# A change to a kernel

A Trainium2 kernel in raw Bass. Each change is traced through the code before it is run; then its result is given, and at the end why.

## The inputs

From the reference program:

~~~python
kernel_name = 'mk_seq_postln_d1_jaxref_r8_9eb48a'
~~~

The reference program's inputs, by name, type and shape:

~~~text
L0_attn_hidden_states: float32 [16, 256, 256]
L0_attn_qkv_w: float32 [6144, 256]
L0_attn_out_w: float32 [256, 2048]
L0_attn_gate_w: float32 [2048, 256]
L0_attn_norm_w: float32 [2048]
L0_ffn_gate_w: float32 [256, 64]
L0_ffn_bias: float32 [64]
L0_ffn_w_gate: float32 [64, 256, 96]
L0_ffn_w_up: float32 [64, 256, 96]
L0_ffn_w_down: float32 [64, 96, 256]
L0_ffn_ws_gate: float32 [256, 96]
L0_ffn_ws_up: float32 [256, 96]
L0_ffn_ws_down: float32 [96, 256]
~~~

## The kernel

This version passes the check below. Parts that the changes do not touch are left out, as marked.

~~~python
import concourse.bass as bass
from concourse import mybir
from contextlib import ExitStack
F32 = mybir.dt.float32
F16 = mybir.dt.float16
U32 = mybir.dt.uint32
ALU = mybir.AluOpType
ACT = mybir.ActivationFunctionType
P = 128
SEQS, T, HID = 16, 256, 256
TOK = SEQS * T
HEADS, HD = 32, 64
INNER = HEADS * HD
QH = 4
# ... lines 15 to 17 left out
NC = HID // P
QW, GW, OW = NC * 3 * 256, NC * 256, 2 * HID
PREP = QW + GW + OW
W_SCALE = 1024.0
EPS = 1e-5
EXP, TOPK, GROUPS, TOPG, FF = 64, 6, 8, 4, 96
CAP = 2 * ((2 * 128) * TOPK // EXP)
# ... lines 25 to 38 stand in the diff
FINALS = TOK // P // FIN
FACT = 4
UNIT_EARLY = 3
UEV = 4
UNITS_AHEAD = 12
FIRST_PAIRS = 12
# ... lines 45 to 50 left out
    n = PARTS if quad < EARLY else 2
    return [(i * (PARTS * PART // n), (i + 1) * (PARTS * PART // n)) for i in range(n)]
# ... lines 53 to 58 stand in the diff
def wait_apart(eng, passed, *waits):
    for sem, v in waits:
        wait(eng, sem, v)
    eng.sem_inc(passed, 1)
class Chain:
    def __init__(self, eng, sem, before, passed=None):
        self.eng, self.sem, self.before, self.n, self.passed = eng, sem, before, 0, passed
    def link(self, instruction):
        self.n += 1
        instruction.then_inc(self.sem, 1)
    def ready(self):
        if self.passed is None:
            self.eng.wait_ge(self.sem, self.before + self.n)
# ... lines 72 to 78 stand in the diff
    x_t = x.rearrange("(b t p) n -> b p t n", t=NT, p=P)
# ... lines 80 to 86 stand in the diff
        def sb(name, shape, dt=F32):
            return ctx.enter_context(nc.sbuf_tensor(f"sb_{name}", shape, dt))
        def sem(name):
            return ctx.enter_context(nc.semaphore(name))
# ... lines 91 to 102 left out
        qh = [sb(f"qh{i}", [P, 2, T], F16) for i in range(2)]
        ql = [sb(f"ql{i}", [P, 2, T], F16) for i in range(2)]
        kh = [sb(f"kh{i}", [P, 2, T], F16) for i in range(2)]
        kl = [sb(f"kl{i}", [P, 2, T], F16) for i in range(2)]
# ... lines 107 to 110 left out
        S = sb("S", [P, QH, T + P])
# ... lines 112 to 119 left out
        whole_S = [S, Shl[:, :, :].rearrange("p w n -> p (w n)").bitcast(F32).rearrange("p (h n) -> p h n", h=QH)]
# ... lines 121 to 134 left out
        wsh = in_xr[:, 0:NC * 2 * FF].rearrange("p (c n) -> p c n", c=NC)
# ... lines 136 to 141 left out
        wsd = sb("wsd", [FF, HID])
        b2 = sb("b2", [P, NT, EXP])
        ident = sb("ident", [P, P])
        triu = sb("triu", [P, T], F16)
# ... lines 146 to 161 left out
        cumb = sb("cumb", [EXP, T + CAP])
        carry = sb("carry", [EXP, 1])
        vals = sb("vals", [EXP, CAP])
        found = sb("found", [EXP, CAP], U32)
# ... lines 166 to 195 stand in the diff
        in_w, in_d = 8, NQ * QH * T // PAIR_W
        ring = [W32[:, r * PAIR_W:(r + 1) * PAIR_W] for r in range(in_w)]
        ring += [D1[:, r * PAIR_W:(r + 1) * PAIR_W] for r in range(in_d)]
        ring += [Wo32[:, r * PAIR_W:(r + 1) * PAIR_W] for r in range(RING - in_w - in_d)]
        ring_gu = [s[:, 0:4 * NC * FF].rearrange("p (e c n) -> p e c n", e=2, c=NC) for s in ring]
        ring_d = [s[0:FF, 4 * NC * FF:PAIR_W].rearrange("p (e n) -> p e n", e=2) for s in ring]
# ... lines 202 to 204 left out
        units += [W[:, late + j * 2 * NC * T:late + (j + 1) * 2 * NC * T] for j in range(SEQS - 1 - UNIT_EARLY)]
        units = [u.rearrange("p (w c n) -> p w c n", w=2, c=NC) for u in units] + [x1hl[:, :, :, :]]
        us, uu = q32, k32
# ... lines 208 to 220 stand in the diff
        s_init = sem("s_init")
        s_tri = sem("s_tri")
# ... lines 223 to 261 left out
        s_ugu, s_uact, s_ush = sem("s_ugu"), sem("s_uact"), sem("s_ush")
# ... lines 263 to 265 left out
        s_find = sem("s_find")
        s_rows = sem("s_rows")
# ... lines 268 to 282 stand in the diff
        s_fv, s_frs, s_nm, s_fo, s_out = sem("s_fv"), sem("s_frs"), sem("s_nm"), sem("s_fo"), sem("s_out")
        block = ctx.enter_context(nc.Block())
        HALF = [(0, 64), (64, 128)]
# ... lines 286 to 292 stand in the diff
        def sequences(eng, step):
            for q in range(NQ):
                step(0, q)
            with eng.Fori(1, SEQS) as b:
# ... lines 297 to 309 left out
        def _(sp):
# ... lines 311 to 314 left out
            def load_decays(Q):
                wait(sp, s_decay[Q % 2], 16 * (Q // 2))
# ... lines 317 to 322 left out
            load_weights(1)
            load_decays(0)
# ... lines 325 to 331 stand in the diff
            for Q in range(3, NQ):
                load_weights(Q)
                load_decays(Q)
                if Q == NQ // 2:
                    for dst, src in small:
                        sp.dma_start(dst, src).then_inc(s_const, 16)
            sp.wait_ge(s_init, 1)
            sp.dma_start(sums[UNITS_AHEAD * T:TOK, :].rearrange("(p r) m -> p r m", p=P),
                         zeros[:, :].unsqueeze(1).broadcast_to([P, (TOK - UNITS_AHEAD * T) // P, HID])).then_inc(s_zero, 16)
            for i, done in enumerate((s_rows, s_x1r, s_x1s)):
                at = REGIONS * TOK + i * P
                sp.dma_start(sums[at:at + P, :], zeros[:, :]).then_inc(done, 16)
# ... lines 344 to 346 left out
            def store_x1(b):
                sp.wait_ge(s_x1, b)
                sp.dma_start(x1_t[bass.ds(b - 1, 1)].rearrange("o p t n -> (o p) t n"), xr[:, :, 0:HID]).then_inc(s_x1r, 16)
# ... lines 350 to 365 left out
            load_tokens(SEQS)
# ... lines 367 to 374 stand in the diff
                load_unit(j)
            sp.wait_ge(s_g, STEPS)
            for j in range(UNIT_EARLY, SEQS - 1):
# ... lines 378 to 381 left out
            for r in range(in_w, FIRST_PAIRS):
                load_pair(r, r)
# ... lines 384 to 399 stand in the diff
        @block.tensor
        def _(pe):
            def group(dst, terms, **kw):
                for i, (a, m) in enumerate(terms):
# ... lines 404 to 406 left out
            def tokens(b, part, c, t0, n):
                at = (b % 2) * (NC * T) + (c * T + t0)
# ... lines 409 to 420 left out
            def project_q(b, q, g):
# ... lines 422 to 424 left out
                wait(pe, s_ve, g)
                transposed(b, q, pA, lambda c: c * 256).then_inc(s_q, 1)
            def project_k(b, q, g):
                weights_split(b, q, 1)
                wait(pe, s_ge, g)
                transposed(b, q, pB, lambda c: PART + c * 256).then_inc(s_k, 1)
# ... lines 431 to 438 left out
            def project_gate(b, q, g):
                weights_split(b, q, 3)
                pe.wait_ge(s_ke, g + 1)
                transposed(b, q, pB, lambda c: 3 * PART + c * 256).then_inc(s_g, 1)
# ... lines 443 to 516 left out
            def unit_gate_up(j):
# ... lines 518 to 526 left out
                if j < UNITS_AHEAD:
                    wait(pe, s_uact, j - 1)
                    bank = pGU[j % 2]
                else:
                    pe.wait_ge(s_uev, j)
                    bank = pO
# ... lines 533 to 603 left out
            for b in range(SEQS + 1):
# ... lines 605 to 669 stand in the diff
                    unit_down(DOWN_AT[p])
        @block.scalar
        def _(act):
            def split_weights(Q, parts=range(PARTS + 1)):
# ... lines 674 to 676 left out
                for n, (a, z_) in enumerate(split_ranges(Q)):
# ... lines 678 to 681 left out
                    nc.scalar.activation(Wv[:, 0, Q, a:z_], stage[:, i, a:z_], ACT.Copy, scale=W_SCALE).then_inc(s_wh, 1)
# ... lines 683 to 692 left out
            def act_q(q, g):
                act.wait_ge(s_q, g + 1)
                wait(act, s_ql, g)
                wait(act, s_S, 2 * (g - 1))
                bank = pA[:, :].rearrange("p (u n) -> p u n", u=2)
                nc.scalar.activation(q32[:, :, :], bank, ACT.Silu, scale=1 / W_SCALE)
                nc.scalar.activation(qh[q % 2][:, :, :], bank, ACT.Silu, scale=1 / W_SCALE).then_inc(s_qe, 1)
            def act_k(q, g):
                act.wait_ge(s_k, g + 1)
                wait(act, s_kl, g)
                bank = pB[:, :].rearrange("p (u n) -> p u n", u=2)
                nc.scalar.activation(k32[:, :, :], bank, ACT.Silu, scale=1 / W_SCALE)
                nc.scalar.activation(kh[q % 2][:, :, :], bank, ACT.Silu, scale=1 / W_SCALE).then_inc(s_ke, 1)
            def act_v(q, g):
                act.wait_ge(s_v, g + 1)
                if isinstance(g, int) and g <= WHOLE:
                    wait(act, s_C, g - 1)
# ... lines 710 to 713 left out
                nc.scalar.activation(values_at(g)[:, :, :].rearrange("p t n -> p (t n)"), pA[:, :], ACT.Silu,
                                     scale=1 / W_SCALE).then_inc(s_ve, 1)
# ... lines 716 to 721 left out
            def high_S(h, i):
# ... lines 723 to 726 left out
                a, z_ = HALVES[i]
# ... lines 728 to 740 left out
            def unit_inner(j):
                act.wait_ge(s_ugu, j + 1)
                wait(act, s_udn, j - 1)
                bank = pGU[j % 2] if j < UNITS_AHEAD else pO
# ... lines 745 to 780 left out
            def evacuate_router(b):
                act.wait_ge(s_r, b)
                nc.scalar.activation(th[:, :, :].rearrange("p t n -> p (t n)"), pC[:, 0:NT * EXP], ACT.Tanh,
                                     scale=0.5).then_inc(s_th, 1)
            def step(b, q):
# ... lines 786 to 826 left out
                if isinstance(b, int) and b == 0 and q == NQ - 1:
                    act.wait_ge(s_const, 16 * 8)
                    nc.scalar.activation(wshh[:, :, :], wsh, ACT.Copy, scale=W_SCALE).then_inc(s_wshh, 1)
# ... lines 830 to 841 left out
            nc.scalar.activation(xh[:, 0:NC * T], xs[:, :], ACT.Copy).then_inc(s_xh, 1)
            split_weights(0)
# ... lines 844 to 870 stand in the diff
                    unit_keep(DOWN_AT[p])
            for c in range(FINALS):
                act.wait_ge(s_nm, c + 1)
                for k in range(FIN):
                    last = nc.scalar.activation(fin[c][:, 1, k, :], fin[c][:, 0, k, :], ACT.Identity,
                                                scale=frs[:, c % FACT, k:k + 1], bias=nmr[:, c % FACT, k:k + 1])
# ... lines 877 to 880 left out
        def _(dve):
            def split_weights(Q, parts=range(PARTS + 1)):
                i = Q % 2
                for n, (a, z_) in enumerate(split_ranges(Q)):
# ... lines 885 to 887 left out
                    nc.vector.scalar_tensor_tensor(Wv[:, 1, Q, a:z_], stage[:, i, a:z_], W_SCALE, Wv[:, 0, Q, a:z_],
                                                   ALU.mult, ALU.subtract).then_inc(s_wl, 1)
# ... lines 890 to 899 left out
            def gate(q, h):
                dve.wait_ge(s_C, h + 1)
                dve.wait_ge(s_ge, h + 1)
                wait(dve, s_yl, h)
                nc.vector.scalar_tensor_tensor(y32[:, :], gt[q % 2][:, :], 1.0, pC[:, :], ALU.add, ALU.mult).then_inc(s_y, 1)
# ... lines 905 to 907 left out
            def low_q(q, g):
                dve.wait_ge(s_qe, g + 1)
                nc.vector.tensor_tensor(ql[q % 2][:, :, :], q32[:, :, :], qh[q % 2][:, :, :], ALU.subtract).then_inc(s_ql, 1)
            def low_k(q, g):
                dve.wait_ge(s_ke, g + 1)
                nc.vector.tensor_tensor(kl[q % 2][:, :, :], k32[:, :, :], kh[q % 2][:, :, :], ALU.subtract).then_inc(s_kl, 1)
            def decayed(b, q, h, part):
# ... lines 915 to 923 left out
                a, z_ = HALVES[part]
# ... lines 925 to 947 left out
            def statistics(b):
                chain = Chain(dve, s_ln1, LN1_LINKS * (b - 1), s_dve_passed)
# ... lines 950 to 967 left out
                route["chain"].link(nc.vector.scalar_tensor_tensor(scb[:, :, :], th[:, :, :], 0.5, b2[:, :, :], ALU.mult, ALU.add))
# ... lines 969 to 977 left out
                route["chain"].link(nc.vector.tensor_tensor(gs[:, :, 0:GROUPS], best[:, :, :, 0], best[:, :, :, 1], ALU.add))
# ... lines 979 to 993 left out
                route["chain"].link(nc.vector.tensor_tensor(uns[:, :, :], grep[:, :, 0:GROUPS], gs[:, :, 0:GROUPS], ALU.is_equal))
# ... lines 995 to 998 left out
                route["chain"].link(nc.vector.scalar_tensor_tensor(out3[0], dropped, NEG, out3[1], ALU.mult, ALU.add))
# ... lines 1000 to 1015 left out
            def weigh_selected(b):
                dve.wait_ge(s_mask, b)
                dve.wait_ge(s_sc01, b)
                for t in range(NT):
                    last = nc.vector.scalar_tensor_tensor(wsel[:, t, :], mask[:, t, :], 1.0, sc[:, t, :], ALU.mult, ALU.mult,
                                                          accum_out=wsum[:, t:t + 1])
# ... lines 1022 to 1032 left out
            def unit_product(j):
                dve.wait_ge(s_uact, j + 1)
                nc.vector.tensor_tensor(us[0:FF, j % 2, :], us[0:FF, j % 2, :], uu[0:FF, j % 2, :], ALU.mult).then_inc(s_ush, 1)
# ... lines 1036 to 1060 left out
            def step(b, q):
# ... lines 1062 to 1150 left out
                if isinstance(b, int) and b == 0 and q == NQ - 1:
                    dve.wait_ge(s_decay[q % 2], 16 * (q // 2 + 1))
                    dve.wait_ge(s_wshh, 1)
# ... lines 1154 to 1160 stand in the diff
            for a, value in ((ones[:, :], 1.0), (gs[:, :, :], NEG), (first[:, :], 0.0), (ids[:, :], 4 * FAR)):
                nc.vector.memset(a, value)
# ... lines 1163 to 1166 left out
            dve.wait_ge(s_nwin, 16)
            nc.vector.tensor_scalar(nw[:, :], nw[:, :], W_SCALE, None, ALU.mult).then_inc(s_nw, 1)
# ... lines 1169 to 1215 stand in the diff
                if c < FINALS:
                    dve.wait_ge(s_fl[c], 16)
                    if c >= UNITS_AHEAD:
                        dve.wait_ge(s_fp, c - UNITS_AHEAD + 1)
                    nc.vector.tensor_tensor(fin[c][:, 0, :, :], fin[c][:, 0, :, :], fin[c][:, 1, :, :], ALU.add).then_inc(s_fadd, 1)
# ... lines 1221 to 1228 left out
                if c >= 2:
                    i = (c - 2) % FACT
                    dve.wait_ge(s_frs, c - 1)
                    nc.vector.scalar_tensor_tensor(nmr[:, i, :], fmv[:, i, :, 0], -1.0, frs[:, i, :],
                                                   ALU.mult, ALU.mult).then_inc(s_nm, 1)
                if 1 <= c <= FINALS:
                    dve.wait_ge(s_fag, c)
                    nc.vector.tensor_scalar(vv[:, :], fmv[:, (c - 1) % FACT, :, 1], EPS, None, ALU.add).then_inc(s_fv, 1)
# ... lines 1237 to 1242 left out
        def _(pool):
            def split_tokens(b):
                at = (b % 2) * (NC * T)
# ... lines 1246 to 1249 left out
                nc.gpsimd.tensor_copy(xh[:, bass.ds(at, NC * T)], xs[:, :]).then_inc(s_xh, 1)
                pool.wait_ge(s_xh, b + 1)
                nc.gpsimd.tensor_tensor(xl[:, bass.ds(at, NC * T)], xs[:, :], xh[:, bass.ds(at, NC * T)], ALU.subtract).then_inc(s_x, 1)
            def add_squares(b, q, h):
# ... lines 1254 to 1256 left out
                else:
                    pool.wait_ge(s_sq, h + 1)
                    wait(pool, s_acc, h)
                    nc.gpsimd.tensor_tensor(acc[:, :], acc[:, :], sq[:, :], ALU.add).then_inc(s_acc, 1)
                if q == NQ - 1:
                    pool.wait_ge(s_acc, h + 1)
                    nc.gpsimd.tensor_tensor(acc[:, 0:T], acc[:, 0:T], acc[:, T:2 * T], ALU.add).then_inc(s_fold, 1)
            def unit_product(j):
                pool.wait_ge(s_uact, j + 1)
                nc.gpsimd.tensor_tensor(us[0:FF, j % 2, :], us[0:FF, j % 2, :], uu[0:FF, j % 2, :], ALU.mult).then_inc(s_ush, 1)
            def step(b, q):
# ... lines 1268 to 1279 left out
                if last_b and q == 0:
                    unit_product(0)
                    unit_product(1)
# ... lines 1283 to 1289 stand in the diff
            nc.gpsimd.memset(mhalf[:, :], -0.5).then_inc(s_mhalf, 1)
            nc.gpsimd.iota(vals[:, :], [[1, CAP]], base=1, channel_multiplier=0, allow_small_or_imprecise_dtypes=True).then_inc(s_mhalf, 1)
            sequences(pool, step)
            def gather(p):
                r = p % XRING
                wait(pool, s_mh, p + 1 - XRING)
# ... lines 1296 to 1301 stand in the diff
                                             wo[:, p % OUTBUF, :], None, compute_op=ALU.add).then_inc(s_sc[p % 2], 16)
            pool.wait_ge(s_idx, 1)
# ... lines 1304 to 1316 stand in the diff
                if UNITS_AHEAD <= c < FINALS:
                    pool.wait_ge(s_fl[c], 16)
                    pool.wait_ge(s_uev, SEQS)
                    nc.gpsimd.tensor_tensor(fin[c][:, 1, :, :], fin[c][:, 1, :, :], late_sh[c - UNITS_AHEAD], ALU.add).then_inc(s_fp, 1)
# ... lines 1321 to 1324 left out
def kernel(**inputs):
# ... lines 1326 to 1333 left out
    slope = ((1.0 / 2.0 ** (8.0 / HEADS)) ** (np.arange(HEADS, dtype=np.float32) + np.float32(1.0))).astype(np.float32)
    slope = (slope * np.float32(1.0 - 0 / (32 - 1 + 1e-05) + 1e-05)).astype(np.float32)
    dist = np.arange(T)[None, :] - np.arange(P)[:, None]
    decay = np.where(dist >= 0, np.exp(-slope.astype(np.float64)[:, None, None] * np.maximum(dist, 0)), 0.0).astype(np.float32)
# ... lines 1338 to 1349 stand in the diff
        "x": x,
        "xT": x.T,
        "wprep": np.concatenate([qkv, gate, wout], axis=2),
# ... lines 1353 to 1357 left out
        "bias2": np.broadcast_to(a["L0_ffn_bias"][None, None, :], (P, NT, EXP)),
        "w_shared": by_chunk(np.concatenate([a["L0_ffn_ws_gate"], a["L0_ffn_ws_up"]], axis=1)),
        "w_shared_down": a["L0_ffn_ws_down"],
# ... lines 1361 to 1367 stand in the diff
    aps = {k: nc.dram_tensor(k, v.shape, mybir.dt.from_np(v.dtype), kind="ExternalInput").ap() for k, v in arrays.items()}
    out = nc.dram_tensor("out", (TOK, HID), F32, kind="ExternalOutput").ap()
# ... lines 1370 to 1372 left out
~~~

## The check

Each version is built for the chip and then run in the instruction-level simulator with its race detector on. The run must end, and the outputs must be finite and agree with the reference within bounds. A version can fail by a data race, a semaphore race, a deadlock, NaN or inf, wrong values, a read of memory that it has not written, or a refusal by the build. The simulator fills memory that was never written with NaN and refuses most reads of bytes that still belong to an earlier tile. The race detector takes semaphore waits and drains, with what follows from them, as order. Queue order serves between TensorE's matmuls and transposes, except in the row-tile case below; on another engine it does not order a compute instruction's write after an earlier compute instruction's read, whatever the distance. It also counts as data races, when nothing orders them, two engines on one PSUM bank and 32-partition quadrant, reads included; two matmuls from different row tiles of one tiling mode into one bank and quadrant; and two Pool instructions in which different Q7 cores both read or both write the same 16 partitions, the cores being counted from each operand's start partition. A wait on an engine's compute instruction covers its earlier compute instructions. Most reads of SBUF or PSUM bytes last written under another tensor's name are refused, padding included.

## Change 1, to the kernel above

~~~diff
--- before.py
+++ after.py
@@ -25,14 +25,17 @@
 ROUTE_SCALE = 2.5
 PAIRS = EXP // 2
 ROW = HID + EXP
-BANDS = 112
-BAND = 64
+TILES = EXP * CAP // P
+KINDS = 3
+BLOCK = 32
+REST = CAP - BLOCK
 NEG = -1e30
 REGIONS = 2
 FAR = 16384.0
 RING = 16
 XRING = 8
-AHEAD = 6
+AHEAD = 8
+EQS, EQB = 8, 4
 OUTBUF = 4
 PAIR_W = 2 * 2 * NC * FF + 2 * HID
 FIN = 2
@@ -53,6 +56,11 @@
 def parts_split(quad, part):
     before = sum(len(split_ranges(i)) + 1 for i in range(quad))
     return before + part * len(split_ranges(quad)) // PARTS + 1
+def experts_of(t):
+    g, kind = t // KINDS, t % KINDS
+    if kind < 2:
+        return [[8 * g + 4 * kind + j] for j in range(4)]
+    return [[8 * g + 2 * j, 8 * g + 2 * j + 1] for j in range(4)]
 def wait(eng, sem, value):
     if not (isinstance(value, int) and value <= 0):
         eng.wait_ge(sem, value)
@@ -72,7 +80,7 @@
         else:
             wait_apart(self.eng, self.passed, (self.sem, self.before + self.n))
 def block_kernel(nc, x, xT, wprep, normw, decay, eye, tri, w_router, bias2, w_shared, w_shared_down,
-                 w_experts, w_down, slot_consts, dummy_rows, out):
+                 w_experts, w_down, slot_consts, row_consts, out):
     grows = nc.dram_tensor("gather_rows", (TOK, ROW), F32, kind="Internal").ap()
     sums = nc.dram_tensor("sums", (REGIONS * TOK + 3 * P, HID), F32, kind="Internal").ap()
     x1_split = nc.dram_tensor("x1_split", (SEQS, P, 2 * NC * T), F16, kind="Internal").ap()
@@ -80,7 +88,8 @@
     xT_t = xT.rearrange("(c p) (b n) -> b p c n", p=P, b=SEQS)
     shared_t = sums[0:TOK, :].rearrange("(b t p) n -> b p t n", t=NT, p=P)
     x1_t = sums[TOK:2 * TOK, :].rearrange("(b t p) n -> b p t n", t=NT, p=P)
-    ids_t = nc.dram_tensor("slot_ids", (PAIRS, 2, CAP), F32, kind="Internal").ap()
+    ids_main = nc.dram_tensor("slot_ids_main", (EXP, BLOCK), F32, kind="Internal").ap()
+    ids_rest = nc.dram_tensor("slot_ids_rest", (EXP, REST), F32, kind="Internal").ap()
     rows_t = grows.rearrange("(b t p) n -> b p t n", t=NT, p=P)
     out_t = out.rearrange("(c p k) n -> c p k n", p=P, k=FIN)
     with ExitStack() as ctx:
@@ -166,30 +175,41 @@
         foundf = sb("foundf", [EXP, CAP])
         pen = sb("pen", [EXP, CAP])
         cand = sb("cand", [EXP, CAP])
-        ids = sb("ids", [EXP, BAND])
-        idsg = sb("idsg", [EXP, BAND])
-        idss = sb("idss", [EXP, BAND])
-        slotf = sb("slotf", [BANDS, PAIRS])
-        twice = sb("twice", [BANDS, PAIRS])
+        ids = sb("ids", [EXP, CAP])
+        cand_main = sb("cand_main", [EXP, P])
+        cand_rest = sb("cand_rest", [EXP, P])
         first = sb("first", [EXP, 1])
-        slotc = sb("slotc", [EXP, 3 + PAIRS + BAND])
-        dummies = sb("dummies", [P, PAIRS])
-        pick, pairof, region, dummy = (slotc[:, 0:2], slotc[:, 2:2 + PAIRS], slotc[:, 2 + PAIRS:3 + PAIRS],
-                                       slotc[:, 3 + PAIRS:3 + PAIRS + BAND])
-        bandg = sb("bandg", [EXP, BANDS])
-        bands = sb("bands", [EXP, BANDS])
-        gidx = sb("gidx", [BANDS, PAIRS], U32)
-        sidx = sb("sidx", [BANDS, PAIRS], U32)
+        slotc = sb("slotc", [EXP, 12 + 2 * TILES])
+        pick_main, pick_rest = slotc[:, 0:4], slotc[:, 4:12]
+        tile_main, tile_rest = slotc[:, 12:12 + TILES], slotc[:, 12 + TILES:12 + 2 * TILES]
+        rowc = sb("rowc", [P, 2 * TILES + 8 * KINDS])
+        region_less, dummy = rowc[:, 0:TILES], rowc[:, TILES:2 * TILES]
+        onehot = rowc[:, 2 * TILES:2 * TILES + 8 * KINDS].rearrange("p (k n) -> p k n", k=KINDS)
+        slotf = sb("slotf", [P, TILES])
+        slotr = sb("slotr", [P, TILES])
+        gathf = sb("gathf", [P, TILES])
+        count_eq = sb("count_eq", [P, TILES])
+        place = sb("place", [P, TILES])
+        placed = sb("placed", [P, TILES])
+        weight = sb("weight", [P, TILES])
+        weights8 = sb("weights8", [P, 8])
+        gidx = sb("gidx", [P, TILES], U32)
+        sidx = sb("sidx", [P, TILES], U32)
         zeros = sb("zeros", [P, HID])
         flat = stage[:, :, :].rearrange("p s n -> p (s n)")
         at = [0]
         def carve(parts, bufs, n):
             at.append(at[-1] + bufs * n)
             return flat[0:parts, at[-2]:at[-1]].rearrange("p (s n) -> p s n", s=bufs)
-        xg = carve(BANDS, XRING, ROW)
-        wo = carve(BANDS, OUTBUF, HID)
-        xgT = carve(P, 2, NC * BANDS).rearrange("p s (c n) -> p s c n", c=NC)
-        mhs, mh, mhT = carve(BANDS, 2, FF), carve(BANDS, 2, FF), carve(FF, 2, BANDS + CAP)
+        xg = carve(P, XRING, ROW)
+        wo = carve(P, OUTBUF, HID)
+        xgT = carve(P, KINDS + 1, NC * P).rearrange("p s (c n) -> p s c n", c=NC)
+        mhs, mh = carve(P, 2, FF), carve(P, 2, FF)
+        floats = lambda a: a[:, :, :].rearrange("p u n -> p (u n)").bitcast(F32)
+        mhT = [floats(a)[0:FF, :].rearrange("p (s n) -> p s n", s=2) for a in (qh[0], qh[1])]
+        mhT = [mhT[0][:, 0, :], mhT[0][:, 1, :], mhT[1][:, 0, :], mhT[1][:, 1, :]]
+        ysb = [floats(a) for a in ql]
+        equal = [floats(a)[:, s * P:(s + 1) * P] for a in (kh[0], kh[1], kl[0], kl[1]) for s in range(2)]
         W32 = W[:, :].bitcast(F32)
         D1 = D[:, :, :].rearrange("p q n -> p (q n)")
         Wo32 = Wo[:, :, :, :].rearrange("p w q n -> p (w q n)").bitcast(F32)
@@ -208,13 +228,13 @@
         ue = [xh[:, :].bitcast(F32), xl[:, :].bitcast(F32), gt[0][:, :], gt[1][:, :]]
         late_sh = [y32[:, :], sq[:, :]] + [a[:, :, :].rearrange("p t n -> p (t n)") for a in (z, xn)]
         late_sh = [a.rearrange("p (k n) -> p k n", k=FIN) for a in late_sh]
-        S1 = S[:, :, :].rearrange("p h n -> p (h n)")
-        same = S1[0:BANDS, 0:PAIRS * CAP].rearrange("p (k n) -> p k n", k=PAIRS)
+        half_rows = TILES // 2 * P
+        id_rows = [a.rearrange("p h n -> p (h n)")[:, 0:half_rows] for a in (S[:, :, :], whole_S[1])]
         CHUNK = REGIONS * FIN * HID
         fin = [W32[:, i * CHUNK:(i + 1) * CHUNK].rearrange("p (r k n) -> p r k n", r=REGIONS, k=FIN) for i in range(FINALS)]
         pA, pB, pC, pO = [ctx.enter_context(nc.psum_tensor(n, [P, 512], F32)) for n in ("pA", "pB", "pC", "pO")]
         pS = ctx.enter_context(nc.psum_tensor("pS", [P, QH, 512], F32))
-        pT, pH, pHT, pDn = [pA, pS[:, 0, :]], [pB, pS[:, 1, :]], [pC, pC], [pS[:, 2, :], pS[:, 3, :]]
+        pT, pH, pHT, pDn, pM = [pA, pS[:, 0, :]], [pB, pS[:, 1, :]], pC, pS[:, 2, :], pS[:, 3, :]
         pGU, pUD = [pA, pS[:, 0, :]], [pS[:, 2, :], pS[:, 3, :]]
         s_dve_passed, s_pool_passed = sem("s_dve_passed"), sem("s_pool_passed")
         s_const = sem("s_const")
@@ -268,15 +288,16 @@
         s_zero = sem("s_zero")
         s_ids, s_idp, s_idx = sem("s_ids"), sem("s_idp"), sem("s_idx")
         s_slots = sem("s_slots")
-        s_ring = [sem(f"s_ring{i}") for i in range(RING)]
+        s_ring = [sem(f"s_ring{i}") for i in range(RING // 4)]
         s_gath = [sem(f"s_gath{i}") for i in range(XRING)]
         s_mT, s_xgT = sem("s_mT"), sem("s_xgT")
         s_mgu, s_mhs, s_mh = sem("s_mgu"), sem("s_mhs"), sem("s_mh")
         s_mht, s_mhT = sem("s_mht"), sem("s_mhT")
         s_md, s_wo = sem("s_md"), sem("s_wo")
         s_sc = [sem(f"s_sc{i}") for i in range(2)]
-        s_idr, s_idb, s_same, s_twice = sem("s_idr"), sem("s_idb"), sem("s_same"), sem("s_twice")
-        s_sidx = sem("s_sidx")
+        s_idr, s_idb = sem("s_idr"), [sem(f"s_idb{i}") for i in range(2)]
+        s_eq, s_place, s_sidx = sem("s_eq"), sem("s_place"), sem("s_sidx")
+        s_ysb, s_mm = sem("s_ysb"), sem("s_mm")
         s_fl = [sem(f"s_fl{i}") for i in range(FINALS)]
         s_fp = sem("s_fp")
         s_fadd, s_fst, s_fag = sem("s_fadd"), sem("s_fst"), sem("s_fag")
@@ -286,7 +307,7 @@
         TAIL = ["g0 g1", "d0 g2", "d1 g3 d2 g4", "", "g5 g6 d5 g7 d6", "g8 d7 g9 d8 g10 d9", "", "", "g11 d10 d11"]
         BETWEEN = "d3 d4"
         HALVES = [(0, T), (T, T + P)]
-        UP_AT = {2 + 6 * i: UNITS_AHEAD + i for i in range(SEQS - UNITS_AHEAD)}
+        UP_AT = {2 + 5 * i: UNITS_AHEAD + i for i in range(SEQS - UNITS_AHEAD)}
         DOWN_AT = {p + 2: j for p, j in UP_AT.items()}
         def has(g):
             return not isinstance(g, int) or 0 <= g < STEPS
@@ -325,7 +346,7 @@
             load_weights(2)
             load_decays(1)
             small = [(ident[:, :], eye), (triu32, tri), (wr[:, :, :], w_router), (b2[:, :, :], bias2),
-                     (wsh, w_shared), (wsd[:, :], w_shared_down), (slotc[:, :], slot_consts), (dummies[:, :], dummy_rows)]
+                     (wsh, w_shared), (wsd[:, :], w_shared_down), (slotc[:, :], slot_consts), (rowc[:, :], row_consts)]
             sp.wait_ge(s_x, 1)
             sp.dma_start(xs[:, :].rearrange("p (c n) -> p c n", c=NC), xT_t[1]).then_inc(s_xin, 16)
             load_decays(2)
@@ -367,8 +388,8 @@
             def load_unit(j):
                 sp.dma_start(units[j].rearrange("p w c n -> p (w c n)"), x1_split[j]).then_inc(s_un[j >= UNIT_EARLY], 16)
             def load_pair(p, r):
-                sp.dma_start(ring[r][:, 0:4 * NC * FF], w_experts[p]).then_inc(s_ring[r], 16)
-                sp.dma_start(ring[r][0:FF, 4 * NC * FF:PAIR_W], w_down[p]).then_inc(s_ring[r], 16)
+                sp.dma_start(ring[r][:, 0:4 * NC * FF], w_experts[p]).then_inc(s_ring[r // 4], 16)
+                sp.dma_start(ring[r][0:FF, 4 * NC * FF:PAIR_W], w_down[p]).then_inc(s_ring[r // 4], 16)
             sp.wait_ge(s_x1s, 16 * SEQS)
             sp.wait_ge(s_wl, parts_split(NQ - 1, PARTS))
             for j in range(UNIT_EARLY):
@@ -384,16 +405,22 @@
             store_x1(SEQS)
             store_rows(SEQS)
             sp.wait_ge(s_ids, 1)
-            sp.dma_start(ids_t.rearrange("k e n -> (k e) n"), idss[:, 0:CAP]).then_inc(s_idr, 16)
-            sp.wait_ge(s_idr, 16)
-            sp.dma_start(same[BAND:BANDS, :, :], ids_t[:, 0, :].unsqueeze(0).broadcast_to([CAP, PAIRS, CAP])).then_inc(s_idb, 16)
+            sp.dma_start(ids_main, ids[:, 0:BLOCK]).then_inc(s_idr, 16)
+            sp.dma_start(ids_rest, ids[:, BLOCK:CAP]).then_inc(s_idr, 16)
+            sp.wait_ge(s_idr, 32)
+            n = EXP // 8 // 2
+            for i in range(2):
+                rows = id_rows[i].rearrange("p (g n) -> p g n", g=n)
+                for src, at, z_ in ((ids_main, 0, 2 * P), (ids_rest, 2 * P, KINDS * P)):
+                    src = src[i * EXP // 2:(i + 1) * EXP // 2, :].rearrange("(g e) n -> g (e n)", g=n)
+                    sp.dma_start(rows[:, :, at:z_], src.unsqueeze(0).broadcast_to([P, n, z_ - at])).then_inc(s_idb[i], 16)
             sp.wait_ge(s_D, STEPS)
             for p in range(FIRST_PAIRS, PAIRS):
-                sp.wait_ge(s_md, p - FIRST_PAIRS + 1)
+                sp.wait_ge(s_md, p - FIRST_PAIRS + 1 if p < RING else KINDS * ((p - RING) // 4 + 1))
                 load_pair(p, p % RING)
             regions = sums[0:REGIONS * TOK, :].rearrange("(r c p k) n -> c p r k n", r=REGIONS, p=P, k=FIN)
             for i in range(2):
-                sp.wait_ge(s_sc[i], 16 * (PAIRS // 2))
+                sp.wait_ge(s_sc[i], 16 * (TILES // 2))
             for c in range(FINALS):
                 sp.dma_start(fin[c], regions[c]).then_inc(s_fl[c], 16)
             sp.wait_ge(s_out, 16 * FINALS)
@@ -605,65 +632,73 @@
                 for q in range(NQ):
                     step(b, q)
             pe.wait_ge(s_ids, 1)
-            for dst, a in ((pC, bandg), (pO, bands)):
-                last = nc.tensor.matmul(dst[0:BANDS, 0:PAIRS], a[:, :], pairof, start=True, stop=True)
-            last.then_inc(s_idp, 1)
+            nc.tensor.matmul(pC[:, 0:TILES], cand_main[:, :], tile_main, start=True, stop=False)
+            nc.tensor.matmul(pC[:, 0:TILES], cand_rest[:, :], tile_rest, start=False, stop=True).then_inc(s_idp, 1)
             for u in "g11 d10 d11".split():
                 unit(u)
             def keep_busy(p):
                 nc.tensor.matmul(pT[p % 2][:, :], wshh[:, 0, 0:P], x1hl[:, 0, :, :].rearrange("p c n -> p (c n)"),
                                  start=True, stop=True)
-            def transpose_tokens(p):
-                r = p % XRING
-                wait(pe, s_xgT, p - 1)
-                if p >= 1:
-                    keep_busy(p)
-                pe.wait_ge(s_gath[r], 16 * (p // XRING + 1))
+            def transpose_tokens(t):
+                r = t % XRING
+                wait(pe, s_xgT, t - 1)
+                if t >= 1:
+                    keep_busy(t)
+                pe.wait_ge(s_gath[r], 16 * (t // XRING + 1))
                 for c in range(NC):
-                    last = nc.tensor.transpose(pT[p % 2][:, c * P:c * P + BANDS], xg[:, r, c * P:(c + 1) * P],
-                                               ident[0:BANDS, 0:BANDS])
+                    last = nc.tensor.transpose(pT[t % 2][:, c * P:(c + 1) * P], xg[:, r, c * P:(c + 1) * P], ident[:, :])
                 last.then_inc(s_mT, 1)
-            def gate_up(p):
-                r = p % RING
-                pe.wait_ge(s_xgT, p + 1)
-                pe.wait_ge(s_ring[r], 32 * (p // RING + 1))
-                wait(pe, s_mh, p - 1)
+            def gate_up(t):
+                blocks = experts_of(t)
+                pe.wait_ge(s_xgT, t + 1)
+                g = t // KINDS
+                pe.wait_ge(s_ring[g % (RING // 4)], 4 * 32 * (g // (RING // 4) + 1))
+                wait(pe, s_mh, t - 1)
+                parts = len(blocks[0])
                 for c in range(NC):
-                    for e in range(2):
-                        last = nc.tensor.matmul(pH[p % 2][BAND * e:BAND * e + CAP, 0:2 * FF], xgT[:, p % 2, c, BAND * e:BAND * e + CAP],
-                                                ring_gu[r][:, e, c, :], start=(c == 0), stop=(c == NC - 1))
+                    for h in range(parts):
+                        for j, b in enumerate(blocks):
+                            at = slice(BLOCK * j, BLOCK * (j + 1))
+                            last = nc.tensor.matmul(pH[t % 2][at, 0:2 * FF], xgT[:, t % KINDS + h, c, at],
+                                                    ring_gu[b[h] // 2 % RING][:, b[h] % 2, c, :],
+                                                    start=(c == 0 and h == 0), stop=(c == NC - 1 and h == parts - 1))
                 last.then_inc(s_mgu, 1)
-            def transpose_inner(p):
-                pe.wait_ge(s_mh, p + 1)
-                wait(pe, s_mhT, p)
-                nc.tensor.transpose(pHT[p % 2][0:FF, 0:BANDS], mh[:, p % 2, :], ident[0:BANDS, 0:BANDS])
-                if p == 0:
-                    pe.wait_ge(s_same, 1)
-                nc.tensor.matmul(pHT[p % 2][0:FF, BANDS:BANDS + CAP], mh[BAND:BANDS, p % 2, :], same[BAND:BANDS, p, :],
-                                 start=True, stop=True).then_inc(s_mht, 1)
-            def down(p):
-                pe.wait_ge(s_mhT, p + 1)
-                wait(pe, s_wo, p - 1)
-                for a, e, src, begin, end in ((0, 0, 0, True, False), (BAND, 1, BAND, True, True), (0, 1, BANDS, False, True)):
-                    last = nc.tensor.matmul(pDn[p % 2][a:a + CAP, 0:HID], mhT[:, p % 2, src:src + CAP],
-                                            ring_d[p % RING][:, e, :], start=begin, stop=end)
+            def transpose_inner(t):
+                pe.wait_ge(s_mh, t + 1)
+                wait(pe, s_mhT, t)
+                nc.tensor.transpose(pHT[0:FF, 0:P], mh[:, t % 2, :], ident[:, :]).then_inc(s_mht, 1)
+            def down(t):
+                blocks = experts_of(t)
+                pe.wait_ge(s_mhT, t + 1)
+                wait(pe, s_ysb, t)
+                parts = len(blocks[0])
+                for h in range(parts):
+                    for j, b in enumerate(blocks):
+                        at = slice(BLOCK * j, BLOCK * (j + 1))
+                        last = nc.tensor.matmul(pDn[at, 0:HID], mhT[t % KINDS + h][:, at], ring_d[b[h] // 2 % RING][:, b[h] % 2, :],
+                                                start=(h == 0), stop=(h == parts - 1))
                 last.then_inc(s_md, 1)
+            def merge(t):
+                pe.wait_ge(s_ysb, t + 1)
+                pe.wait_ge(s_eq, t + 1)
+                wait(pe, s_wo, t)
+                nc.tensor.matmul(pM[:, 0:HID], equal[t % EQS], ysb[t % 2], start=True, stop=True).then_inc(s_mm, 1)
             pe.wait_ge(s_ge, STEPS)
             pe.wait_ge(s_Sm, 2 * STEPS)
             pe.wait_ge(s_uact, UNITS_AHEAD)
             pe.wait_ge(s_uev, UNITS_AHEAD)
-            for bank in pH + pDn:
-                nc.tensor.matmul(bank[0:BANDS, 0:HID], zeros[:, 0:BANDS], zeros[:, 0:HID], start=True, stop=True)
             transpose_tokens(0)
-            for p in range(PAIRS + 2):
-                if p + 1 < PAIRS:
+            for p in range(TILES + 3):
+                if p + 1 < TILES:
                     transpose_tokens(p + 1)
-                if p < PAIRS:
+                if p < TILES:
                     gate_up(p)
-                if 1 <= p <= PAIRS:
+                if 1 <= p <= TILES:
                     transpose_inner(p - 1)
-                if p >= 2:
+                if 2 <= p <= TILES + 1:
                     down(p - 2)
+                if p >= 3:
+                    merge(p - 3)
                 if p in UP_AT:
                     unit_gate_up(UP_AT[p])
                 if p in DOWN_AT:
@@ -844,27 +879,47 @@
             sequences(act, step)
             for u in TAIL[NQ].split():
                 unit(u)
-            def evacuate(p):
-                act.wait_ge(s_mT, p + 1)
-                wait(act, s_mgu, p - 1)
-                bank = pT[p % 2][:, :].rearrange("p (c n) -> p c n", c=4)
-                nc.scalar.activation(xgT[:, p % 2, :, :], bank[:, 0:NC, 0:BANDS], ACT.Copy).then_inc(s_xgT, 1)
-            def inner(p):
-                act.wait_ge(s_mgu, p + 1)
-                wait(act, s_mh, p - 1)
-                nc.scalar.activation(mhs[:, p % 2, :], pH[p % 2][0:BANDS, 0:FF], ACT.Silu).then_inc(s_mhs, 1)
-            def evacuate_inner(p):
-                act.wait_ge(s_mht, p + 1)
-                wait(act, s_md, p - 1)
-                nc.scalar.activation(mhT[:, p % 2, :], pHT[p % 2][0:FF, 0:BANDS + CAP], ACT.Copy).then_inc(s_mhT, 1)
+            def evacuate(t):
+                act.wait_ge(s_mT, t + 1)
+                wait(act, s_mgu, t + 1 - KINDS)
+                kind = t % KINDS
+                bank = pT[t % 2][:, 0:NC * P].rearrange("p (c n) -> p c n", c=NC)
+                if kind < 2:
+                    last = nc.scalar.activation(xgT[:, kind, :, :], bank, ACT.Copy)
+                else:
+                    for h in range(2):
+                        to, at = [a.rearrange("p c (j h n) -> p c j h n", j=4, h=2)[:, :, :, h, :] for a in (xgT[:, kind + h, :, :], bank)]
+                        last = nc.scalar.activation(to, at, ACT.Copy)
+                last.then_inc(s_xgT, 1)
+            def inner(t):
+                act.wait_ge(s_mgu, t + 1)
+                wait(act, s_mh, t - 1)
+                nc.scalar.activation(mhs[:, t % 2, :], pH[t % 2][:, 0:FF], ACT.Silu).then_inc(s_mhs, 1)
+            def evacuate_inner(t):
+                act.wait_ge(s_mht, t + 1)
+                wait(act, s_md, t + 1 - KINDS)
+                kind = t % KINDS
+                if kind < 2:
+                    last = nc.scalar.activation(mhT[kind], pHT[0:FF, 0:P], ACT.Copy)
+                else:
+                    for h in range(2):
+                        to, at = [a.rearrange("p (j h n) -> p j h n", j=4, h=2)[:, :, h, :] for a in (mhT[kind + h], pHT[0:FF, 0:P])]
+                        last = nc.scalar.activation(to, at, ACT.Copy)
+                last.then_inc(s_mhT, 1)
+            def weighted(t):
+                act.wait_ge(s_md, t + 1)
+                wait(act, s_mm, t - 1)
+                nc.scalar.activation(ysb[t % 2], pDn[:, 0:HID], ACT.Copy, scale=weight[:, t:t + 1]).then_inc(s_ysb, 1)
             evacuate(0)
-            for p in range(PAIRS + 1):
-                if p + 1 < PAIRS:
+            for p in range(TILES + 2):
+                if p + 1 < TILES:
                     evacuate(p + 1)
-                if p < PAIRS:
+                if p < TILES:
                     inner(p)
-                if p >= 1:
+                if 1 <= p <= TILES:
                     evacuate_inner(p - 1)
+                if p >= 2:
+                    weighted(p - 2)
                 if p in UP_AT:
                     unit_inner(UP_AT[p])
                 if p in DOWN_AT:
@@ -1154,7 +1209,7 @@
                     nc.vector.scalar_tensor_tensor(wshl[:, :, :], wsh, W_SCALE, wshh[:, :, :], ALU.mult,
                                                    ALU.subtract).then_inc(s_wshl, 1)
                 if isinstance(b, int) and b == SEQS and q == 3:
-                    for a in (wo, mh):
+                    for a in (xgT[:, 2:4, :, :], floats(qh[1])[0:FF, :]):
                         nc.vector.memset(a, 0.0)
             nc.vector.memset(zeros[:, :], 0.0).then_inc(s_init, 1)
             nc.vector.memset(z[:, :, :], 0.0).then_inc(s_z, 1)
@@ -1169,47 +1224,53 @@
             split_weights(0, (PARTS,))
             sequences(dve, step)
             route["slots"].ready()
-            chain = Chain(dve, s_slots, 0)
-            nc.vector.scalar_tensor_tensor(idss[:, :], ids[:, :], region, dummy, ALU.add, ALU.min)
-            chain.link(nc.vector.tensor_scalar(idsg[:, :], ids[:, :], float(TOK - 1), None, ALU.min))
-            chain.ready()
-            for dst, src in ((bandg, idsg), (bands, idss)):
-                for e, (a, z_) in enumerate(((0, BAND), (BAND, BANDS))):
-                    last = nc.vector.tensor_scalar(dst[:, a:z_], src[:, 0:z_ - a], pick[:, e:e + 1], None, ALU.mult)
+            for dst, at, z_, n, pick in ((cand_main, 0, BLOCK, 4, pick_main), (cand_rest, BLOCK, CAP, 8, pick_rest)):
+                shape = [EXP, n, z_ - at]
+                last = nc.vector.tensor_tensor(dst[:, :].rearrange("e (l s) -> e l s", l=n), ids[:, at:z_].unsqueeze(1).broadcast_to(shape),
+                                               pick.unsqueeze(2).broadcast_to(shape), ALU.mult)
             last.then_inc(s_ids, 1)
             dve.wait_ge(s_idp, 1)
-            nc.vector.tensor_copy(gidx[:, :], pC[0:BANDS, 0:PAIRS])
-            nc.vector.tensor_copy(slotf[:, :], pO[0:BANDS, 0:PAIRS]).then_inc(s_idx, 1)
-            def find_doubles():
-                dve.wait_ge(s_idx, 1)
-                dve.wait_ge(s_idb, 16)
-                mine = slotf[BAND:BANDS, :].unsqueeze(2).broadcast_to([CAP, PAIRS, CAP])
-                nc.vector.tensor_tensor(same[BAND:BANDS, :, :], same[BAND:BANDS, :, :], mine, ALU.is_equal).then_inc(s_same, 1)
-                dve.wait_ge(s_same, 1)
-                nc.vector.tensor_reduce(twice[BAND:BANDS, :], same[BAND:BANDS, :, :], mybir.AxisListType.X, ALU.add).then_inc(s_twice, 1)
-                dve.wait_ge(s_twice, 1)
-                nc.vector.copy_predicated(slotf[BAND:BANDS, :], twice[BAND:BANDS, :].bitcast(U32), dummies[BAND:BANDS, :]).then_inc(s_twice, 1)
-                dve.wait_ge(s_twice, 2)
-                nc.vector.tensor_copy(sidx[:, :], slotf[:, :]).then_inc(s_sidx, 1)
-            find_doubles()
-            def evacuate(p):
-                dve.wait_ge(s_md, p + 1)
-                if p >= OUTBUF:
-                    dve.wait_ge(s_sc[p % 2], 16 * (p // 2 + 1 - OUTBUF // 2))
-                nc.vector.tensor_copy(wo[:, p % OUTBUF, :], pDn[p % 2][0:BANDS, 0:HID]).then_inc(s_wo, 1)
-            for p in range(PAIRS + 2):
-                if p < PAIRS:
+            chain = Chain(dve, s_slots, 0)
+            nc.vector.tensor_copy(slotf[:, :], pC[:, 0:TILES])
+            chain.link(nc.vector.tensor_scalar(gathf[:, :], pC[:, 0:TILES], float(TOK - 1), None, ALU.min))
+            chain.ready()
+            nc.vector.tensor_copy(gidx[:, :], gathf[:, :]).then_inc(s_idx, 1)
+            chain.link(nc.vector.tensor_tensor(slotr[:, :], slotf[:, :], region_less, ALU.add))
+            unit_product(UNITS_AHEAD - 1)
+            def find_equals(n):
+                a, z_ = n * EQB, (n + 1) * EQB
+                dve.wait_ge(s_idb[a * P // half_rows], 32)
+                wait(dve, s_mm, z_ - EQS)
+                if n == 0:
+                    chain.ready()
+                for t in range(a, z_):
+                    rows = id_rows[t * P // half_rows][:, t * P % half_rows:t * P % half_rows + P]
+                    nc.vector.scalar_tensor_tensor(equal[t % EQS], rows, slotf[:, t:t + 1], triu[:, 0:P], ALU.is_equal, ALU.mult,
+                                                   accum_out=count_eq[:, t:t + 1]).then_inc(s_eq, 1)
+                dve.wait_ge(s_eq, z_)
+                nc.vector.scalar_tensor_tensor(place[:, a:z_], count_eq[:, a:z_], FAR, slotr[:, a:z_], ALU.mult, ALU.add).then_inc(s_place, 1)
+                dve.wait_ge(s_place, 2 * n + 1)
+                nc.vector.tensor_tensor(placed[:, a:z_], place[:, a:z_], dummy[:, a:z_], ALU.min).then_inc(s_place, 1)
+                dve.wait_ge(s_place, 2 * n + 2)
+                nc.vector.tensor_copy(sidx[:, a:z_], placed[:, a:z_]).then_inc(s_sidx, 1)
+            find_equals(0)
+            def evacuate(t):
+                dve.wait_ge(s_mm, t + 1)
+                if t >= OUTBUF:
+                    dve.wait_ge(s_sc[t % 2], 16 * (t // 2 + 1 - OUTBUF // 2))
+                nc.vector.tensor_copy(wo[:, t % OUTBUF, :], pM[:, 0:HID]).then_inc(s_wo, 1)
+            for p in range(TILES + 3):
+                if p < TILES:
                     dve.wait_ge(s_mhs, p + 1)
                     wait(dve, s_mht, p - 1)
-                    for e in range(2):
-                        a = BAND * e
-                        last = nc.vector.scalar_tensor_tensor(
-                            mh[a:a + CAP, p % 2, :], mhs[a:a + CAP, p % 2, :],
-                            xg[a:a + CAP, p % XRING, HID + 2 * p + e:HID + 2 * p + e + 1], pH[p % 2][a:a + CAP, FF:2 * FF],
-                            ALU.mult, ALU.mult)
-                    last.then_inc(s_mh, 1)
-                if p >= 2:
-                    evacuate(p - 2)
+                    at = HID + p // KINDS * 8
+                    nc.vector.scalar_tensor_tensor(weights8[:, :], xg[:, p % XRING, at:at + 8], 1.0, onehot[:, p % KINDS, :],
+                                                   ALU.mult, ALU.mult, accum_out=weight[:, p:p + 1])
+                    nc.vector.tensor_tensor(mh[:, p % 2, :], mhs[:, p % 2, :], pH[p % 2][:, FF:2 * FF], ALU.mult).then_inc(s_mh, 1)
+                if p >= 3:
+                    evacuate(p - 3)
+                if p % EQB == EQB - 1 and p + 1 < TILES:
+                    find_equals(p // EQB + 1)
                 if p in UP_AT:
                     unit_product(UP_AT[p])
             for c in range(FINALS + 2):
@@ -1283,7 +1344,7 @@
                 if last_b and q == 1:
                     unit_product(2)
                 if last_b and q == 3:
-                    for j in range(4, UNITS_AHEAD):
+                    for j in range(4, UNITS_AHEAD - 1):
                         unit_product(j)
                 if q == 4 and not last_b:
                     split_tokens(b + 1)
@@ -1296,6 +1357,7 @@
                 nc.gpsimd.indirect_dma_start(xg[:, r, :], None, grows[:, :],
                                              bass.IndirectOffsetOnAxis(ap=gidx[:, p:p + 1], axis=0)).then_inc(s_gath[r], 16)
             def scatter(p):
+                pool.wait_ge(s_sidx, p // EQB + 1)
                 pool.wait_ge(s_wo, p + 1)
                 wait(pool, s_sc[p % 2], 16 * (p // 2))
                 nc.gpsimd.indirect_dma_start(sums[:, :], bass.IndirectOffsetOnAxis(ap=sidx[:, p:p + 1], axis=0),
@@ -1304,13 +1366,12 @@
             pool.wait_ge(s_rows, 16 * (SEQS + 1))
             for p in range(AHEAD):
                 gather(p)
-            pool.wait_ge(s_sidx, 1)
             pool.wait_ge(s_zero, 16)
             pool.wait_ge(s_x1r, 16 * (SEQS + 1))
             for i, done in enumerate(s_ust):
                 pool.wait_ge(done, 16 * len(range(i, UNITS_AHEAD, UEV)))
-            for p in range(PAIRS):
-                if p + AHEAD < PAIRS:
+            for p in range(TILES):
+                if p + AHEAD < TILES:
                     gather(p + AHEAD)
                 scatter(p)
             for c in range(FINALS + 2):
@@ -1338,12 +1399,15 @@
     decay = decay.reshape(NQ, QH, P, T).transpose(0, 2, 1, 3).reshape(NQ, P, QH * T)
     tri = np.concatenate([np.triu(np.ones((P, P), np.float32)), np.ones((P, T - P), np.float32)], axis=1)
     e = np.arange(EXP)
-    region = e // 2 % REGIONS
-    dummy = REGIONS * TOK + P * region + BAND * (e % 2)
-    pair = np.arange(PAIRS)
-    slot_consts = np.concatenate([e[:, None] % 2 == np.arange(2)[None, :], e[:, None] // 2 == np.arange(PAIRS)[None, :],
-                                  TOK * region[:, None], dummy[:, None] + np.arange(BAND)[None, :]],
-                                 axis=1).astype(np.float32)
+    t = np.arange(TILES)
+    r = np.arange(P)
+    slot_consts = np.concatenate([e[:, None] % 4 == np.arange(4)[None, :], e[:, None] % 8 == np.arange(8)[None, :],
+                                  e[:, None] // 4 == (t // KINDS * 2 + t % KINDS - 99 * (t % KINDS == 2))[None, :],
+                                  e[:, None] // 8 == (t // KINDS - 99 * (t % KINDS < 2))[None, :]], axis=1).astype(np.float32)
+    mine = [r // BLOCK, 4 + r // BLOCK, r // REST]
+    row_consts = np.concatenate([np.broadcast_to((TOK * (t % REGIONS) - FAR)[None, :], (P, TILES)),
+                                 REGIONS * TOK + P * (t % REGIONS)[None, :] + r[:, None]] +
+                                [m[:, None] == np.arange(8)[None, :] for m in mine], axis=1).astype(np.float32)
     by_chunk = lambda w: w.reshape(NC, P, -1).transpose(1, 0, 2)
     gu = np.stack([a["L0_ffn_w_gate"], a["L0_ffn_w_up"]], axis=1).reshape(PAIRS, 2, 2, NC, P, FF)
     arrays = {
@@ -1361,7 +1425,7 @@
         "w_experts": gu.transpose(0, 4, 1, 3, 2, 5).reshape(PAIRS, P, 4 * NC * FF),
         "w_down": a["L0_ffn_w_down"].reshape(PAIRS, 2, FF, HID).transpose(0, 2, 1, 3).reshape(PAIRS, FF, 2 * HID),
         "slot_consts": slot_consts,
-        "dummy_rows": (REGIONS * TOK + P * (pair % REGIONS)[None, :] + np.arange(P)[:, None]).astype(np.float32),
+        "row_consts": row_consts,
     }
     arrays = {k: np.ascontiguousarray(v) for k, v in arrays.items()}
     nc = bacc.Bacc("TRN2", target_bir_lowering=False, num_devices=1)
~~~

### Trace

1. The diff, in order.
 - Constants: TILES = 64*48/128 = 24, KINDS 3, BLOCK 32, REST 16, AHEAD 8, EQS 8, EQB 4. BANDS and BAND go.
 - `experts_of`; input `row_consts`; DRAM `ids_main`, `ids_rest`.
 - SBUF: `ids` [64,48], `cand_main`, `cand_rest`, `slotc` [64,60], `rowc` [128,72], the [128,24] tables, and new carves. `mhT`, `ysb` and `equal` lie in qh, ql, kh and kl. `id_rows` lies in S and Shl.
 - PSUM: pHT = pC, pDn = pS bank 2, pM = pS bank 3.
 - Semaphores: four `s_ring`, two `s_idb`, and `s_eq`, `s_place`, `s_ysb`, `s_mm`. UP_AT step is 5.
 - SP: id round trip, ring waits, final waits.
 - PE: id matmuls, tile stages, `merge`.
 - ACT: evacuations, `weighted`.
 - DVE: memsets, candidates, `unit_product(UNITS_AHEAD - 1)`, `find_equals`, the tile loop.
 - Pool: products stop at 10; `s_sidx` is waited per scatter.
 - Host: the constant tables.

2. Layout. If stage holds 2*PREP = 5120 columns (its declaration is left out), the carves end at 2560, 3584, 4608, 4800 and 4992, so they fit. qh as F32 is 256 columns, two `mhT` halves of 128. kh and kl give eight 128-column slots, equal to EQS. S is 4*384 = 1536 = half_rows. These close.

3. Id routing. Tile 0 takes experts 0..3, tile 1 takes 4..7, tile 2 takes 0..7 with 16 slots each. `tile_main` compares e//4 with 2g+kind and `tile_rest` compares e//8 with g; -99 removes the other kinds. For tile 2, row 17 is expert 1, slot 33, matching `r // REST` and block 0 of `experts_of`. A broadcast group is 256 main plus 128 rest columns, which is three tiles. SP waits 32 on `s_idr` before reading DRAM back, and DVE waits 32 on `s_idb`. The order and indices agree.

4. Duplicates. `equal[p,m]` is (same id) times (m >= p), and `merge` sums p <= m, so only the last copy holds the total and only it has count 1. Count 1 gives slotf + region. Count 2 adds 16384 and `min` selects the dummy row. Dummies are distinct per partition and region. Scatters to one region are serialised by `wait(pool, s_sc[p % 2], 16 * (p // 2))`. Values close.

5. PSUM groups. `gate_up` starts once per 32-partition quadrant, and the Trainium skill's PSUM page says groups in different quadrants of one bank are independent. For kind 2, h = 0 and h = 1 accumulate with complementary zero columns. DVE memsets `xgT[:, 2:4]` and qh[1] before `s_ids`, and later ACT writes touch only the h columns. Whether the last qh[1] read precedes (16,3) depends on omitted lines.

6. Tile loop by hand. Tile 3 reuses xgT slot 0: `evacuate(3)` waits s_mgu 1. `evacuate_inner(3)` waits s_md 1. `down(3)` waits s_ysb 3, `merge(3)` waits s_wo 3, `weighted(3)` waits s_mm 2. `find_equals(2)` at p = 7 waits s_mm 4, and merge(4) is already needed by evacuate(4). `find_equals(5)` at p = 19 waits s_mm 16. Tile 23: `evacuate(23)` waits 160 on s_sc[1], i.e. scatter 19, same `wo` slot. `gather(8)` waits s_mh 1, which also covers the earlier weight read of xg. No cycle appears.

7. Ring. Group g waits 128*(g//4+1) on s_ring[g%4]; eight DMAs give 128. Pair 16 waits s_md 3, after tiles 0..2 have passed the first wait, and pair 28 waits 12. This closes.

8. Does repeated writing of `weights8` have an order? Tile 1's write waits s_mhs 2 and s_mht 0. Neither requires s_mh 1, since `gate_up(1)` and `inner(1)` wait s_mh 0. So two DVE writes of the same scratch have only queue order. The check's wording names write after read; for write after write on one engine it is not explicit. This remains a possible data race, though the scratch is never read.

9. The moved product. Pool now runs `for j in range(4, UNITS_AHEAD - 1)`, ending with product 10. DVE runs `unit_product(UNITS_AHEAD - 1)`, product 11. Both end in `.then_inc(s_ush, 1)`. In order, product 10 makes the count 11 and product 11 makes it 12. The wait inside `unit_down` is left out; a shared counter in unit order means down 10 needs 11. Can DVE's product 11 increment before Pool's product 10?
 DVE waits `dve.wait_ge(s_uact, 12)`. ACT's `unit_inner(11)` waits s_ugu 12 and `wait(act, s_udn, j - 1)` = 10, which is down 9 and hence s_ush 10, products 0..9. PE's tail is "g11 d10 d11", so gate-up 11 is issued before down 10. Its printed wait is s_uact 10. None of these waits asks for product 10.

10. Could later Pool work, needed by DVE, order product 10 first? In the earlier version Pool's product 11 stood at (16, q=3) and waited s_uact 12, from PE's g11, which is issued after `pe.wait_ge(s_ids, 1)`. If DVE's path to `s_ids` had needed Pool work after that product, the passing kernel would have deadlocked. So no Pool work following these products stands before `s_ids`. DVE's later waits, chain, `s_idp` and `s_uact`, lead back to no Pool work from product 10 on. The last closing path fails: Pool's product 10 and DVE's product 11 are unordered.

11. Consequence. After products 0..9 the count is 10. DVE's increment can make it 11 while Pool is still multiplying us slot 0, and PE's down 10 is released by the wrong increment. The engines run independently. Before the change both increments were on Pool, with product 10 ahead of product 11. Later products are safe: unit 12's gate-up follows d11 on PE.

12. Ranking. The s_ush fault is met at the tail units, before the tile loop, and is a wait two different increments can meet. The `weights8` overwrite comes later and is less certain. Indices, values and progress close. The forecast is a semaphore race on s_ush, with residual doubt from omitted lines.

Verdict before the run: it fails with a semaphore race (chance of passing: 24 in 100).

### Result

The version failed with a semaphore race.

~~~text
SemaphoreRace: DVE (I-18900) increments semaphore 173:s_ush from 11 to 12 and is not ordered after PE (I-16217)'s wait for it >= 11, which can be met by Pool (I-19488) (incremented it to 11) and also by this update: on hardware the wait may pass after either.
~~~

## Trying a fix

Steps 9 to 11 found it: DVE's product 11 makes s_ush 12, unordered against Pool's product 10, which makes it 11 for PE's `unit_down(10)` wait. DVE must wait for count 11 before product 11; this keeps the moved product on DVE.

~~~diff
--- before.py
+++ after.py
@@ -1237,4 +1237,5 @@
             nc.vector.tensor_copy(gidx[:, :], gathf[:, :]).then_inc(s_idx, 1)
             chain.link(nc.vector.tensor_tensor(slotr[:, :], slotf[:, :], region_less, ALU.add))
+            dve.wait_ge(s_ush, UNITS_AHEAD - 1)
             unit_product(UNITS_AHEAD - 1)
             def find_equals(n):
~~~

DVE's increment to 12 now follows Pool's increment to 11, the last one that PE's wait counts, so no other update can meet that wait. Product 10 needs gate-up 10 and ACT's unit 10, both ahead of this point without DVE's product 11, so no cycle should appear. Products 12 to 15 follow on DVE in unit order. The remaining doubt is the repeated write of `weights8` and faults behind left-out lines that the first report may have hidden. Chance of passing: 83 in 100.

The patched version failed with a data race.

~~~text
RaceCondition: Single-core race (core 0)
WRITE(sb_weights8) without proper synchronization with prior op WRITE(sb_weights8) which is DVE instruction #1992, but this WRITE is only synchronized with DVE instructions through #1990.
Prior Instruction I-18915 : DVE TensorScalarPtr wait:S[s_mhs]>=1 out=[dt.float32@sb_weights8_set:[[8, 128], [1, 8]], dt.float32@sb_weight_set:[[24, 128], [1, 1]]] in=[dt.float32@sb_stage_set+256:[[5120, 128], [1, 8]], 1, dt.float32@sb_rowc_set+48:[[72, 128], [1, 8]]] op0=AluOpType.mult reverse0=False op1=AluOpType.mult reverse1=False apply_transpose=False is_tensor_scalar_addr=False is_scalar_tensor_tensor=True is_tensor_tensor_scan=False negate_second_output=False 
[cut]
~~~

### A second try, on top of the first

The s_ush fault is gone; the run shows a second fault that it hid, the one left open in step 8. The prior write is DVE's #1992, tile 0: it waits s_mhs 1 and reads stage at +256 and rowc at +48, the first xg slot's weights and `onehot` kind 0. The change's new `scalar_tensor_tensor` into `weights8` runs again for tile 1, after s_mhs 2 and no s_mht wait. ACT's `inner(1)` asks nothing of s_mh, so DVE is known finished only through #1990. Later tiles reach s_mh p - 1 at most through s_mht, still one short. Each write needs the previous tile's write finished. A wait for s_mh p supplies that, as the increment of tile p - 1 comes after its `weights8` write and covers it.

~~~diff
--- before.py
+++ after.py
@@ -1265,4 +1265,5 @@
                     dve.wait_ge(s_mhs, p + 1)
                     wait(dve, s_mht, p - 1)
+                    wait(dve, s_mh, p)
                     at = HID + p // KINDS * 8
                     nc.vector.scalar_tensor_tensor(weights8[:, :], xg[:, p % XRING, at:at + 8], 1.0, onehot[:, p % KINDS, :],
~~~

At tile p DVE has already issued p increments of s_mh, one per earlier tile, so the wait always ends and adds no cycle. It covers every earlier `weights8` write; at p = 0 the helper emits nothing. The reused DVE buffers `mh`, `wo` and `equal` already wait on s_mht, s_sc and s_mm, and the remaining new tables use separate columns. What remains is a third fault hidden behind this report or in left-out lines. Chance of passing: 86 in 100.

The patched version passed the check.

The run confirms both waits together; the patched version was not run on a chip. The patch removes both reported races and keeps product 11 on DVE. Product 11 now waits for Pool's product 10, and each tile's weight step for the previous tile's product. The first wait orders an increment that could release PE too early. The second only satisfies the check: no printed line reads `weights8`, so the order of its writes changes no result. "Later tiles reach s_mh p - 1 at most through s_mht, still one short" is too broad: before tiles 4, 8, 12, 16 and 20, `find_equals` waits on a later `s_eq` increment of DVE's own, which covers the previous `weights8` write.

## Why change 1 failed

For a wait for at least a count, an uncounted increment large enough to meet it in place of a counted one is safe only when it is ordered after the wait or after the increments that the wait counted; the run's message applies this rule. Before the change both products stood on Pool in order.

The second message shows the data-race rule: queue order on DVE does not order a write after an earlier write of the same bytes either. `weights8` and its repeated write are new with the change.

A chip could be harmed by the first fault: the engines are independent processors, as the Trainium skill's architecture page says, so down 10 could read `us` slot 0 before Pool's multiply lands (not run). No printed line reads `weights8`.

The trace in hindsight. Steps 9 to 11 decided it, and they hold. Step 9 rested on the left-out wait in `unit_down`; the message's wait for 11 agrees with its likely reading. Step 10 inferred Pool's order against `s_ids` from the passing kernel not deadlocking, and the reported missing order agrees.

Step 8's doubt about `weights8` was right: the second run refused exactly the overwrite by tile 1, which the first run had not reported. Step 12 rightly ranked it behind `s_ush`. Step 5's question about the last read of `qh[1]` still rests on left-out lines; the patched version passes with that memset.

To carry over. When one of several increments of a counting semaphore moves to another engine, check that the new engine has waited for the consumer's wait on the previous count, or for the increments that this wait counts. A wait on the moved work's own input may not give that order. Under this check, two writes of the same scratch bytes by an engine other than TensorE need an order beyond the queue, even if the scratch is never read.
